# A change to a kernel

A Trainium2 kernel in raw Bass. Each change is traced through the code before it is run; then its result is given, and at the end why.

## The inputs

From the reference program:

~~~python
kernel_name = 'mk_perceiver_d1_seqx_r2_348fa1'
~~~

The reference program's inputs, by name, type and shape:

~~~text
x: float32 [32, 32, 512]
ctx_768: float32 [32, 257, 384]
L0_xattn_ln1_g: float32 [512]
L0_xattn_ln1_b: float32 [512]
L0_xattn_ln2_g: float32 [384]
L0_xattn_ln2_b: float32 [384]
L0_xattn_Wq: float32 [512, 512]
L0_xattn_bq: float32 [512]
L0_xattn_Wk: float32 [384, 512]
L0_xattn_bk: float32 [512]
L0_xattn_Wv: float32 [384, 512]
L0_xattn_bv: float32 [512]
L0_xattn_Wo: float32 [512, 512]
L0_xattn_bo: float32 [512]
L0_attn_Wq: float32 [512, 512]
L0_attn_bq: float32 [512]
L0_attn_Wk: float32 [512, 512]
L0_attn_bk: float32 [512]
L0_attn_Wv: float32 [512, 512]
L0_attn_bv: float32 [512]
L0_attn_Wo: float32 [512, 512]
L0_attn_bo: float32 [512]
L0_ffn_gate_w: float32 [8, 512]
L0_ffn_balance_bias: float32 [8]
L0_ffn_w1: float32 [8, 1024, 512]
L0_ffn_w2: float32 [8, 512, 1024]
~~~

## The kernel

This version passes the check below. Parts that the changes do not touch are left out, as marked.

~~~python
from contextlib import ExitStack
import numpy as np
import concourse.bass as bass
from concourse import mybir
F32 = mybir.dt.float32
F16 = mybir.dt.float16
I32 = mybir.dt.int32
U32 = mybir.dt.uint32
ALU = mybir.AluOpType
ACT = mybir.ActivationFunctionType
AX = mybir.AxisListType
ds = bass.ds
P = 128
B, L, D = 32, 32, 512
KEYS, DC = 257, 384
KC, CC = D // P, DC // P
TOK = B * L
TILES = TOK // P
PAIRS = TILES // 2
BT = P // L
HEADS, HD = 16, 32
E, EH = 8, 1024
# ... lines 23 to 30 left out
EXPERT = KC * EH + HC * D
# ... lines 32 to 37 left out
LOGIT_BANK = (4, 4, 6, 2)
COUNT_BANKS = ((0, 1), (0, 1), (0, 1))
CONST = {}
_at = 0
for _name, _width in (("ident", P), ("before", P), ("ones", P), ("cos", L), ("sin", L), ("left_mask", 60),
                      ("low", E * E), ("tile_no", 32), ("steps", 8)):
    CONST[_name] = slice(_at, _at + _width)
# ... lines 45 to 48 left out
for _name, _width in (("ln1_g", KC), ("ln1_b", KC), ("bq", KC), ("ln2_g", CC), ("ln2_b", CC), ("bk", KC), ("bv", KC),
                      ("sbq", KC), ("sbk", KC), ("sbv", KC)):
    COLS[_name] = slice(_at, _at + _width)
# ... lines 52 to 54 left out
ROWS = {"bo": slice(0, D), "sbo": slice(D, 2 * D), "balance": slice(2 * D, 2 * D + E)}
ROWS_W = 2 * D + E
SEMS = """const_in x_in0 x_in1 x_in left_in qk_in0 qk_in1 qk_in2 qk_in3 vo_weights_in self_qk_in self_vo_in
# ... lines 58 to 62 left out
qkb_ps qkb bias_const bias_const_ps left_bias bv_step m1_ps m1_hi m1_lo m2_ps m2_hi m2_lo bvo_ps bvo x1_hi x1_lo x2a_hi x2a_lo
cx_ve cx_rstd r_ps r_out
qk_ps qkT qb_ps q_bias sc_ps max_step sc_nb sc_exp sc_rinv sc_pm pT_ps pT cv_ps cv_raw cv cvT_ps y_ps x_new
# ... lines 66 to 68 left out
route rt_sel rt_cnt_ps rt_exp rt_slots rt_map zrow_fill zrow xs_zero rows_set scattered
xg_in0 xg_in1 fields xgT_ps xgT0 xgT turning h_ps h h_hi h_lo hT_ps0 hT_ps1 hT0 hT1 y2_ps y2 gate_parts gate idx scat added out_spare
ident16 finished staged w_hi w1_lo w2_lo""".split()
def program(nc, t_in, out):
    with ExitStack() as ctx:
# ... lines 74 to 79 left out
        bank = [ctx.enter_context(nc.psum_tensor(f"bank{i}", [P, 512], F32)) for i in range(8)]
# ... lines 81 to 89 left out
        ctx_region = sb("ctx_region", [P, 4 * BT * 2 * DC])
        ctxT_region = sb("ctxT_region", [P, 2 * CC * BT * KEYS])
        small = sb("small", [P, 600])
# ... lines 93 to 105 left out
        ident = const("ident")
        class Carve:
            def __init__(self, region, at, end):
                self.region, self.at, self.end = region, at, end
            def take(self, *shape):
                n = int(np.prod(shape))
                assert self.at + n <= self.end, (self.at, n, self.end)
                part = self.region[:, self.at:self.at + n]
                self.at += n
# ... lines 115 to 118 left out
                return part.rearrange(pattern, **dict(zip(names, shape)))
        c = Carve(wbuf, 0, EXPERT)
        m1, m2 = c.take(KC * DC), c.take(CC * D)
        m1 = m1.bitcast(F16).rearrange("p (a k d) -> p a k d", a=2, k=KC)
        m2 = m2.bitcast(F16).rearrange("p (a k d) -> p a k d", a=2, k=CC)
# ... lines 124 to 129 left out
        c = Carve(wbuf, KC * DC + CC * D, EXPERT)
# ... lines 131 to 140 left out
        x2a = c.take(CC * 2 * P).bitcast(F16).rearrange("p (a k t) -> p a k t", a=2, k=CC)
        ctx_n = ctx_region[:, :].rearrange("p (s b c d) -> p s b c d", s=4, b=BT, c=2)
        ctxT = ctxT_region[:, :].rearrange("p (t c b k) -> p t c b k", t=2, c=CC, b=BT)
        c = Carve(misc, 0, 3072)
        qkT = c.take(CC, 2 * P)
# ... lines 146 to 150 left out
        p_mask = c.take(2, B)
# ... lines 152 to 158 left out
        ve2, rstd2 = c.take(2), c.take(2)
# ... lines 160 to 162 left out
        cx_rstd = c.take(4, 8)
        l_stats, l_mv, l_ve, l_rstd = c.take(6), c.take(2), c.take(1), c.take(1)
        bias_terms, bias_total = c.take(KC), c.take(1)
        wk_sum, bv_total, cv_sum, cv_shift, q_shift = c.take(KC), c.take(KC), c.take(2), c.take(2), c.take(2)
        qk_bias = c.take(CC)
        ln2_g_scaled = c.take(CC)
        bias_of = c.take(KC + 1)
        bias16 = c.take(KC).bitcast(F16).rearrange("p (a k) -> p a k", a=2)
        q_bias = c.take(2)
# ... lines 172 to 174 left out
        neg_half = c.take(8)
        gates = c.take(2, 4)
        fields = c.take(2, 4)
        c = Carve(ctx_region, 0, 4 * BT * 2 * DC)
# ... lines 179 to 181 left out
        k_exp = c.take(KC, 2 * BT, 4, L)
        v = c.take(2, 2, D)
        xfT = c.take(KC, 2 * P)
        c = Carve(ctxT_region, 0, 2 * CC * BT * KEYS)
# ... lines 186 to 210 left out
        c = Carve(ctx_region, 0, 4 * BT * 2 * DC)
# ... lines 212 to 228 left out
        def _(sp):
            x_tiles = x[:, :].rearrange("p (t d) -> p t d", t=TILES)
            x_dram = t_in["x"].rearrange("(t p) d -> p t d", p=P)
            def load_w(w, name, sem):
                sp.dma_start(w, t_in[name].rearrange("(k p) e -> p k e", p=P)).then_inc(sem, 16)
            def load_ctx(tile):
                sp.dma_start(
                    ctx_n[:, tile % 4].rearrange("p b c d -> p b (c d)"),
                    t_in["ctx_768"][tile * BT:(tile + 1) * BT, 0:KEYS - 1, :].rearrange("b (p c) d -> p b (c d)", c=2),
                ).then_inc(ctx_in[tile % 4], 16)
            def load_expert(e, dst):
                for n in range(W_PIECES):
                    if e > 1:
                        sp.wait_ge((s["w1_lo"], s["w2_lo"])[n // 2], 2 * (e - 1) + n % 2 + 1)
                    piece = slice(n * PIECE, (n + 1) * PIECE)
                    sp.dma_start(dst[:, piece], t_in["experts"][e][:, piece]).then_inc(s["staged"], 16)
# ... lines 245 to 256 stand in the diff
            load_ctxT(0)
            load_ctxT(1)
            load_ctx(1)
            sp.dma_start(left_row[0:B, :], t_in["ctx_768"][:, KEYS - 1, :]).then_inc(s["left_in"], 16)
            load_w(wvT, "wvT", s["vo_weights_in"])
            load_w(wo, "wo", s["vo_weights_in"])
            sp.dma_start(x_tiles[:, 2:4], x_dram[:, 2:4]).then_inc(s["x_in1"], 16)
            load_ctx(2)
            sp.dma_start(rows[:, :], t_in["rows"]).then_inc(s["rows_in"], 16)
            sp.dma_start(token_no[:, :], t_in["token_no"]).then_inc(s["rows_in"], 16)
            load_ctx(3)
            sp.dma_start(x_tiles[:, 4:TILES], x_dram[:, 4:TILES]).then_inc(s["x_in"], 16)
            load_w(gate_w[:, :, :], "gate_wT", s["self_vo_in"])
            for pair in range(1, PAIRS):
                for t in range(2):
                    sp.wait_ge(s["sc_ps"], 2 * pair - 1 + t)
                    load_ctxT(2 * pair + t)
                if pair + 1 < PAIRS:
                    for t in range(2):
                        sp.wait_ge(s["cv_ps"], 2 * pair - 1 + t)
                        load_ctx(2 * pair + 2 + t)
                if pair == 2:
                    sp.wait_ge(s["qkb_ps"], 1)
# ... lines 280 to 283 left out
            sp.wait_ge(s["zrow"], 1)
            sp.dma_start(xs_dram.rearrange("(n p) r -> p n r", p=P),
                         zrow[:, None, :].to_broadcast([P, E * TILES + 1, ROW])).then_inc(s["xs_zero"], 16)
            sp.dma_start(out[TOK:TOK + P, :], zrow[:, 0:D]).then_inc(s["out_spare"], 16)
            sp.wait_ge(s["sv_ps"], TILES)
            load_expert(0, expert0)
            sp.wait_ge(s["z_ps"], TILES)
            for e in range(1, E):
                load_expert(e, stage)
            sp.wait_ge(s["out_init"], 16 * TILES)
            sp.wait_ge(s["finished"], 1)
        @block.tensor
        def _(pe):
            def transposes(dst, pieces, sem, identity=ident):
                at = 0
                for piece in pieces:
                    n = piece.shape[0]
                    last = nc.tensor.transpose(dst[0:piece.shape[1], at:at + n], piece, identity[0:n, 0:n])
                    at += n
                last.then_inc(sem, 1)
            def queries_T(pair):
                for t in range(2):
                    pe.wait_ge(s["ln2_out"], 2 * pair + t + 1)
                    for k in range(KC):
                        at = k % 2 * 256 + t * P
                        last = nc.tensor.transpose(bank[k // 2][:, at:at + P], xn[:, t, k * P:(k + 1) * P], ident)
                    last.then_inc(s["x1T_ps"], 1)
            for e in range(KC):
                pe.wait_ge(qk_in[e], 32)
                pe.wait_ge(s["folded"], e + 1)
                for d in range(KC):
                    mm = nc.tensor.matmul(bank[2 + d][:, 0:DC + 1], wqT[:, e, d * P:(d + 1) * P], wkT[:, e, 0:DC + 1],
                                          start=(e == 0), stop=(e == KC - 1))
                    if e == KC - 1:
                        mm.then_inc(s["m1_ps"], 1)
# ... lines 319 to 322 left out
            for k in range(CC):
                for e in range(KC):
                    mm = nc.tensor.matmul(bank[7][:, 256 + k:257 + k], wkT[:, e, k * P:(k + 1) * P], col("bq", e),
                                          start=(e == 0), stop=(e == KC - 1))
            mm.then_inc(s["qkb_ps"], 1)
            def roots_spread(pair):
                pe.wait_ge(s["x1T"], pair + 1)
                pe.wait_ge(s["cx_rstd"], 2 * pair + 2)
                if pair == 0:
# ... lines 332 to 344 stand in the diff
                pe.wait_ge(s["left_bias"], 1)
                nc.tensor.matmul(bank[5][:, 256:257], const("ones"), bias_total, start=True, stop=True)\
                    .then_inc(s["bias_const_ps"], 1)
                pe.wait_ge(s["left_bias"], 2)
                asked_bias(0)
            def join_values():
                pe.wait_ge(s["vo_weights_in"], 32)
# ... lines 352 to 365 stand in the diff
                mm.then_inc(s["bvo_ps"], 1)
            def asked(pair):
                pe.wait_ge(s["x1_lo"], pair + 1)
                if pair == 0:
                    pe.wait_ge(s["m1_lo"], KC)
                elif pair > 1:
                    pe.wait_ge(s["x_new"], 2 * pair - 2)
                for d in range(CC):
                    if pair == 0 and d == 2:
                        pe.wait_ge(s["qkb"], 1)
                    for k in range(KC):
                        for w_part, x_part in PASSES:
                            mm = nc.tensor.matmul(bank[6 + d // 2][:, d % 2 * 256:d % 2 * 256 + 256],
                                                  m1[:, w_part, k, d * P:(d + 1) * P], x1[:, x_part, k, :],
                                                  start=(k == 0 and w_part + x_part == 0), stop=(k == KC - 1 and w_part == 1))
                    if d == 1:
                        mm.then_inc(s["qk_ps"], 1)
                if pair:
                    asked_bias(pair)
                else:
                    mm.then_inc(s["qb_ps"], 1)
            def asked_bias(pair):
                for t in range(2):
                    for k in range(KC):
                        for x_part, b_part in PASSES:
                            mm = nc.tensor.matmul(bank[7][:, 256 + t:257 + t], x1[:, x_part, k, t * P:(t + 1) * P],
                                                  bias16[:, b_part, k:k + 1], start=(k == 0 and x_part + b_part == 0),
                                                  stop=(k == KC - 1 and x_part == 1))
                mm.then_inc(s["qb_ps"], 1)
            def context_scores(pair):
# ... lines 396 to 398 left out
                for t in range(2):
                    pe.wait_ge(ctxT_in[t], 16 * (pair + 1))
                    for k in range(CC):
                        for b in range(BT):
                            mm = nc.tensor.matmul(bank[2 + t][b * L:(b + 1) * L, 0:KEYS],
                                                  qkT[:, k, t * P + b * L:t * P + (b + 1) * L], ctxT[:, t, k, b, :],
                                                  start=(k == 0), stop=(k == CC - 1), tile_position=(0, b * L),
                                                  skip_group_check=True)
                    mm.then_inc(s["sc_ps"], 1)
# ... lines 408 to 411 left out
            def context_sums(pair):
                for t in range(2):
                    tile = 2 * pair + t
                    pe.wait_ge(s["pT"], 2 * tile + 2)
                    nc.tensor.matmul(bank[2 + t][:, 0:DC], p_left[0:B, t, :], left_row[0:B, :], start=True, stop=False,
                                     skip_group_check=True)
                    for c2 in range(2):
                        for b in range(BT):
                            at = c2 * P + b * L
                            mm = nc.tensor.matmul(bank[2 + t][b * L:(b + 1) * L, 0:DC], pT[:, t, at:at + L],
                                                  ctx_n[:, tile % 4, b, c2, :], start=False, stop=(c2 == 1),
                                                  tile_position=(0, b * L), skip_group_check=True)
                    mm.then_inc(s["cv_ps"], 1)
            def sums_T(pair):
                for t in range(2):
                    pe.wait_ge(s["cv"], 2 * pair + t + 1)
                    transposes(bank[4 + t], [cv[:, t, k * P:(k + 1) * P] for k in range(CC)], s["cvT_ps"])
            def context_result(pair):
                pe.wait_ge(s["x2a_lo"], 2 * pair + 2)
                pe.wait_ge(s["q_bias"], min(pair + 2, PAIRS))
                if pair == 0:
                    pe.wait_ge(s["bvo"], 3)
                for t in range(2):
                    nc.tensor.matmul(bank[6 + t][:, :], two_rows[:, :], bo16[:, :], start=True, stop=False)
                    for k in range(CC):
                        for x_part, w_part in PASSES:
                            mm = nc.tensor.matmul(bank[6 + t][:, :], x2a[:, x_part, k, t * P:(t + 1) * P], m2[:, w_part, k, :],
                                                  start=False, stop=(k == CC - 1 and x_part == 1))
                    mm.then_inc(s["y_ps"], 1)
# ... lines 441 to 444 left out
            def by_channel(n, first, sem):
                pe.wait_ge(s["sw_lo"], n + 1)
                w = self_weights[n][1]
                for e in range(KC):
                    for k in range(KC):
                        for w_part, x_part in PASSES:
                            mm = nc.tensor.matmul(bank[first + e // 2][:, e % 2 * 256:e % 2 * 256 + 256],
                                                  w[w_part][:, k, e * P:(e + 1) * P], xnT[:, x_part, k, :],
                                                  start=(k == 0 and w_part + x_part == 0), stop=(k == KC - 1 and w_part == 1))
                    if e % 2:
                        mm.then_inc(sem, 1)
# ... lines 456 to 462 left out
            def values(pair):
# ... lines 464 to 470 left out
                for t in range(2):
                    for k in range(KC):
                        for x_part, w_part in PASSES:
                            mm = nc.tensor.matmul(bank[6 + t][:, :], xnT[:, x_part, k, t * P:(t + 1) * P], swv16[w_part][:, k, :],
                                                  start=(k == 0 and x_part + w_part == 0), stop=(k == KC - 1 and x_part == 1))
                    mm.then_inc(s["sv_ps"], 1)
            def scores(pair):
                pe.wait_ge(s["rotated"], 2 * pair + 2 if pair else 1)
                pe.wait_ge(s["k_exp"], pair + 1)
                for t in range(2):
                    for c4 in range(KC):
                        for b in range(BT):
                            mm = nc.tensor.matmul(bank[t][b * L:(b + 1) * L, c4 * P:(c4 + 1) * P],
                                                  q_T[:, c4, t * P + b * L:t * P + (b + 1) * L],
                                                  k_exp[:, c4, t * BT + b, :, :].rearrange("p h l -> p (h l)"),
                                                  start=True, stop=True, tile_position=(0, b * L), skip_group_check=True)
                    mm.then_inc(s["ss_ps"], 1)
# ... lines 488 to 493 left out
            def attend(pair):
                if pair + 1 < PAIRS:
                    pe.wait_ge(s["sq"], 2 * pair + 4)
                for t in range(2):
                    pe.wait_ge(s["p_cols"], 2 * pair + t + 1)
                    pe.wait_ge(s["sv"], 2 * pair + t + 1)
                    for hd in range(HEADS):
                        at = hd % 4 * HD
                        mm = nc.tensor.matmul(bank[2 + t][at:at + HD, hd // 4 * P:(hd // 4 + 1) * P],
                                              v[:, pair % 2, t, hd * HD:(hd + 1) * HD], p_T[:, t, hd, :],
                                              start=True, stop=True, tile_position=(0, at), skip_group_check=True)
                    mm.then_inc(s["ao_ps"], 1)
# ... lines 506 to 515 left out
                for t in range(2):
# ... lines 517 to 522 left out
                    for k in range(KC):
                        mm = nc.tensor.matmul(bank[4 + t][:, :], ao[:, 1, t, k, :], swo16[:, 0, k, :],
                                              start=False, stop=(k == KC - 1))
                    mm.then_inc(s["sy_ps"], 1)
# ... lines 527 to 531 left out
            def logits(pair):
                if pair + 2 < PAIRS:
                    pe.wait_ge(s["sk"], 2 * pair + 6)
                for t in range(2):
                    pe.wait_ge(s["xfT"], 2 * pair + t + 1)
                    for k in range(KC):
                        mm = nc.tensor.matmul(bank[LOGIT_BANK[pair] + t][:, 0:E], xfT[:, k, t * P:(t + 1) * P], gate_w[:, k, :],
                                              start=(k == 0), stop=(k == KC - 1))
                    mm.then_inc(s["z_ps"], 1)
            asked(0)
            for pair in range(PAIRS):
# ... lines 543 to 550 left out
                if pair == 0:
                    pe.wait_ge(s["m2_lo"], CC)
                    pe.wait_ge(s["bvo"], 1)
                pe.wait_ge(s["r_out"], 2 * pair + 2)
# ... lines 555 to 601 left out
            def first_product(tile, b, expert, first=False):
                ready, at = expert
# ... lines 604 to 608 left out
                for half in range(2):
                    for k in range(KC):
                        for x_part, w_part in ((0, HIGH), (1, HIGH), (0, LOW)):
                            mm = nc.tensor.matmul(bank[half][:, :], xgT[:, b, x_part, k * P:(k + 1) * P],
                                                  w16[:, ds(at + (w_part + k * EH + half * 512), 512)],
                                                  start=(k == 0 and x_part + w_part == 0), stop=(k == KC - 1 and w_part == LOW))
                    mm.then_inc(s["h_ps"], 1)
# ... lines 616 to 619 left out
            def second_product(tile, b, expert):
                ready, at = expert
# ... lines 622 to 624 left out
                for k in range(HC):
                    for h_part, w_part in ((0, HIGH), (0, LOW), (1, HIGH)):
                        mm = nc.tensor.matmul(bank[5 + b][:, :], hT[b][:, h_part, k * P:(k + 1) * P],
                                              w16[:, ds(at + (w_part + W2_AT + k * D), D)],
                                              start=(k == 0 and h_part + w_part == 0), stop=(k == HC - 1 and h_part == 1))
                mm.then_inc(s["y2_ps"], 1)
# ... lines 631 to 634 left out
            with pe.Fori(0, (SLOT_TILES - 1) // 2) as i:
                with pe.If(i * 2 < last):
                    experts = experts_of(i * 2)
                    for u in (1, 2):
                        first_product(i * 2 + u, u % 2, experts[u])
                        second_product(i * 2 + (u - 1), (u - 1) % 2, experts[u - 1])
                        hidden_T(i * 2 + u)
# ... lines 642 to 647 stand in the diff
                    act.wait_ge(ps_sem, count + n + 1)
                    for i in range(2):
                        e = 2 * n + i
                        op = scaled(dst[:, e, :], bank[first + n][:, i * 256:i * 256 + 256], 1.0 / W_SCALE, col(bias, e))
                    op.then_inc(sem, 1)
            def scaled(dst, src_, scale, bias):
                return nc.scalar.activation(dst, src_, ACT.Identity, scale=scale, bias=bias)
# ... lines 655 to 661 left out
            def asked_out(pair):
                for k in range(CC):
# ... lines 664 to 671 left out
            def asked_bias_out():
                nc.scalar.activation(q_bias, bank[7][:, 256:258], ACT.Identity, bias=bias_of[:, KC:KC + 1]).then_inc(s["q_bias"], 1)
            def queries_scaled(pair):
                act.wait_ge(s["q_shift"], pair)
                act.wait_ge(s["x1T_ps"], 2 * pair)
                for t in range(2):
                    tile = 2 * pair + t
                    scaled(xn[:, t, :], x[:, tile * D:(tile + 1) * D], rstd2[:, t:t + 1], q_shift[:, t:t + 1]).then_inc(s["ln2_out"], 1)
            def roots_out(pair):
                for t in range(2):
                    act.wait_ge(s["r_ps"], 2 * pair + t + 1)
                    nc.scalar.copy(spread[:, t, 0:KEYS], bank[t][:, 0:KEYS]).then_inc(s["r_out"], 1)
# ... lines 684 to 694 left out
                nc.scalar.activation(self_weights[n][1][0], self_weights[n][0], ACT.Copy, scale=W_SCALE).then_inc(s["sw_hi"], 1)
            queries_out(0)
            for d in range(KC):
                act.wait_ge(s["m1_ps"], d + 1)
                nc.scalar.activation(m1[:, 0, d, :], bank[2 + d][:, 0:DC], ACT.Copy, scale=W_SCALE).then_inc(s["m1_hi"], 1)
            act.wait_ge(s["qkb"], 1)
            asked_out(0)
# ... lines 702 to 709 stand in the diff
                    nc.scalar.activation(probs[:, t, 0:KEYS], probs[:, t, 0:KEYS], ACT.Exp, bias=sc_nb[:, t:t + 1],
                                         scale=X_SCALE, accum_out=sc_sum[:, t:t + 1]).then_inc(s["sc_exp"], 1)
                if pair + 1 == PAIRS:
                    cut_self_high(0)
                if pair == 0:
                    for k in range(CC):
                        act.wait_ge(s["m2_ps"], k + 1)
                        nc.scalar.activation(m2[:, 0, k, :], bank[(6, 7, 0)[k]][:, :], ACT.Copy, scale=ln2_g_scaled[:, k:k + 1])\
                            .then_inc(s["m2_hi"], 1)
                if pair + 1 < PAIRS:
                    queries_out(pair + 1)
                else:
                    cut_self_high(1)
                for t in range(2):
                    tile = 2 * pair + t
# ... lines 725 to 733 left out
                if pair + 1 < PAIRS:
                    asked_out(pair + 1)
                    roots_out(pair + 1)
                else:
                    normalised_out(0)
                for t in range(2):
                    act.wait_ge(s["cvT_ps"], 2 * pair + t + 1)
                    nc.scalar.copy(x2a[:, 0, :, t * P:(t + 1) * P], bank[4 + t][:, 0:DC].rearrange("p (k t) -> p k t", k=CC))\
                        .then_inc(s["x2a_hi"], 1)
                if pair + 2 < PAIRS:
                    queries_scaled(pair + 2)
# ... lines 745 to 760 left out
            def gate_exp(n):
                lo, hi = ROUTED[n]
                act.wait_ge(s["z"], hi)
                nc.scalar.activation(sig[:, lo:hi], z[:, lo:hi], ACT.Exp, scale=-1.0).then_inc(s["rt_exp"], 1)
            def cut_high(src_, at, pieces, before):
                for n in pieces:
                    act.wait_ge(s["staged"], before + 16 * (n + 1))
                    nc.scalar.activation(w16[:, ds(at + (HIGH + n * PIECE), PIECE)], src_[:, n * PIECE:(n + 1) * PIECE],
# ... lines 769 to 773 left out
            def key_columns(pair):
                act.wait_ge(s["rotated"], 2 * pair + 1 if pair else 2)
                for r in range(4):
                    part = slice(r * HD, (r + 1) * HD)
                    op = nc.scalar.copy(k_exp[part, :, :, r, :], kbuf[part].rearrange("p (c b l) -> p c b l", c=KC, l=L))
                op.then_inc(s["k_exp"], 1)
            def probs_out(pair):
                for t in range(2):
                    act.wait_ge(s["s_pT"], 2 * pair + t + 1)
                    for b in range(BT):
                        part = slice(b * L, (b + 1) * L)
                        op = nc.scalar.copy(p_T[part, t, :, b * L:(b + 1) * L],
                                            soft_T[part, t, :].rearrange("p (h l) -> p h l", l=L))
# ... lines 787 to 795 left out
            for pair in range(PAIRS):
# ... lines 797 to 799 left out
                for t in range(2):
                    act.wait_ge(s["s_sub"], 2 * pair + t + 1)
                    nc.scalar.activation(soft[:, t, :], soft[:, t, :], ACT.Exp, scale=H_SCALE).then_inc(s["s_exp"], 1)
# ... lines 803 to 826 left out
            def cut_next_high(tile, pieces):
                new = act.value_load(map_i[0:1, 2, ds(tile, 1)], min_val=0, max_val=1)
                with act.If(new == 1):
                    ready = act.value_load(map_i[0:1, 0, ds(tile, 1)], min_val=1, max_val=E)
                    at = act.value_load(map_i[0:1, 1, ds(tile, 1)], min_val=0, max_val=2 * EXPERT)
                    cut_high(stage, at * -1 + 2 * EXPERT, pieces, ready * (16 * W_PIECES))
# ... lines 833 to 883 left out
        def _(dve):
            steps = {"norm_step": 0, "softmax_step": 0, "max_step": 0, "route": 0}
# ... lines 886 to 893 left out
                norm_mean(stats_, mv_, ve_, ve_sem, len(srcs))
            def norm_mean(stats_, mv_, ve_, ve_sem, n):
                for i in range(n):
                    count(nc.vector.bn_aggr(mv_[:, i, :], stats_[:, i, :]), "norm_step", wait=(i == n - 1))
                nc.vector.tensor_scalar(ve_, mv_[:, :, 1], EPS, None, ALU.add).then_inc(ve_sem, 1)
            def normalise(dst, src, mean, inverse):
                return nc.vector.tensor_scalar(dst, src, mean, inverse, ALU.subtract, ALU.mult)
# ... lines 901 to 907 stand in the diff
                           s["left_ve"])
            def ctx_stats(tile, parts=(0, 1)):
                u, part = tile % 2, ctx_n[:, tile % 4]
                pieces = [part[:, b, c2, :] for b in range(BT) for c2 in range(2)]
                if 0 in parts:
                    if tile > 1:
                        dve.wait_ge(s["cx_rstd"], tile - 1)
                    dve.wait_ge(ctx_in[tile % 4], 16 * (tile // 4 + 1))
                    for i in range(4):
                        count(nc.vector.bn_stats(cx_stats[:, u, i, :], pieces[i]), "norm_step", wait=False)
                if 1 in parts:
                    for i in range(4, 8):
                        count(nc.vector.bn_stats(cx_stats[:, u, i, :], pieces[i]), "norm_step", wait=(i == 7))
                    norm_mean(cx_stats[:, u], cx_mv[:, u], cx_ve[:, u], s["cx_ve"], 8)
            def fold(e):
                dve.wait_ge(qk_in[e], 32)
                key_w = wkT[:, e, 0:DC]
                count(nc.vector.scalar_tensor_tensor(unread[:, 0:DC + 1], wkT[:, e, 0:DC + 1], 1.0, ln2_b_row[:, 0:DC + 1], ALU.mult,
                                                     ALU.mult, accum_out=wkT[:, e, DC:DC + 1]), "norm_step")
                count(nc.vector.scalar_tensor_tensor(key_w, key_w, 1.0, ln2_g_row, ALU.mult, ALU.mult,
                                                     accum_out=wk_sum[:, e:e + 1]), "norm_step")
                nc.vector.scalar_tensor_tensor(key_w, wk_sum[:, e:e + 1].to_broadcast([P, DC]), -1.0 / DC, key_w, ALU.mult,
                                               ALU.add).then_inc(s["folded"], 1)
            def value_bias():
                dve.wait_ge(s["vo_weights_in"], 32)
                for e in range(KC):
                    nc.vector.scalar_tensor_tensor(unread[:, e * DC:(e + 1) * DC], wvT[:, e, :], 1.0, ln2_b_row[:, 0:DC], ALU.mult,
                                                   ALU.mult, accum_out=bv_total[:, e:e + 1]).then_inc(s["bv_step"], 1)
# ... lines 936 to 943 stand in the diff
                if pair:
                    dve.wait_ge(s["ln2_out"], 2 * pair)
                count(nc.vector.tensor_tensor(ve2, mv[:, :, 1], rstd, ALU.mult), "norm_step")
                count(nc.vector.tensor_tensor(ve2, ve2, rstd, ALU.mult), "norm_step")
                nc.vector.tensor_scalar(ve2, ve2, EPS, None, ALU.add).then_inc(s["ln2_ve"], 1)
            def query_root(pair):
                dve.wait_ge(s["ln2_rstd"], pair + 1)
                count(nc.vector.tensor_tensor(rstd2, rstd2, rstd, ALU.mult), "norm_step")
            def first_query_scale():
                query_root(0)
                for t in range(2):
                    normalise(xn[:, t, :], x_at(t), mv[:, t, 0:1], rstd2[:, t:t + 1]).then_inc(s["ln2_out"], 1)
            def query_shift(pair):
                query_root(pair)
                nc.vector.scalar_tensor_tensor(q_shift, mv[:, :, 0], -1.0, rstd2, ALU.mult, ALU.mult).then_inc(s["q_shift"], 1)
# ... lines 959 to 964 stand in the diff
                    tile = 2 * pair + t
                    one, of_keys = slice(t, t + 1), probs[:, t, 0:KEYS]
                    dve.wait_ge(s["r_out"], tile + 1)
                    dve.wait_ge(s["sc_ps"], tile + 1)
                    count(nc.vector.tensor_tensor(of_keys, bank[2 + t][:, 0:KEYS], spread[:, t, 0:KEYS], ALU.mult), "max_step")
                    count(nc.vector.tensor_reduce(sc_max[:, one], of_keys, AX.X, ALU.max), "max_step")
                    count(nc.vector.tensor_tensor(sc_u[:, one], sc_max[:, one], q_bias[:, one], ALU.add), "max_step")
                    nc.vector.tensor_scalar(sc_nb[:, one], q_bias[:, one], sc_u[:, one], X_SCALE, ALU.subtract, ALU.mult)\
                        .then_inc(s["sc_nb"], 1)
            def context_left_probs(pair):
                for t in range(2):
                    tile = 2 * pair + t
                    dve.wait_ge(s["sc_exp"], tile + 1)
                    at = CONST["left_mask"].start + 28 - BT * tile
                    nc.vector.tensor_scalar(p_mask[:, t, :], consts[:, at:at + B], probs[:, t, KEYS - 1:KEYS], None, ALU.mult)\
                        .then_inc(s["sc_pm"], 1)
                    nc.vector.reciprocal(sc_rinv[:, t:t + 1], sc_sum[:, t:t + 1]).then_inc(s["sc_rinv"], 1)
            def probs_scaled(pair):
                for t in range(2):
                    tile = 2 * pair + t
                    by_key = [P, 2, BT, L]
                    dve.wait_ge(s["left_rstd"], 1)
                    dve.wait_ge(s["cx_rstd"], tile + 1)
                    dve.wait_ge(s["pT_ps"], tile + 1)
                    nc.vector.tensor_tensor(pT[:, t, :].rearrange("p (c b q) -> p c b q", c=2, b=BT),
                                            bank[4 + t][:, 0:2 * P].rearrange("p (c b q) -> p c b q", c=2, b=BT),
                                            cx_rstd[:, tile % 4, :].rearrange("p (b c) -> p c b", c=2)[:, :, :, None].to_broadcast(by_key),
                                            ALU.mult).then_inc(s["pT"], 1)
                    nc.vector.tensor_scalar(p_left[0:B, t, :], bank[4 + t][0:B, 2 * P:3 * P], l_rstd[0:B, :], None, ALU.mult)\
# ... lines 994 to 1000 left out
            def sums_low(pair):
                for t in range(2):
                    dve.wait_ge(s["x2a_hi"], 2 * pair + t + 1)
                    tile_at = slice(t * P, (t + 1) * P)
                    nc.vector.tensor_tensor(x2a[:, 1, :, tile_at], bank[4 + t][:, 0:DC].rearrange("p (k t) -> p k t", k=CC),
                                            x2a[:, 0, :, tile_at], ALU.subtract).then_inc(s["x2a_lo"], 1)
# ... lines 1007 to 1019 left out
            def normalised_low(pair):
                for t in range(2):
                    dve.wait_ge(s["xnT"], 2 * pair + t + 1)
                    tile_at = slice(t * P, (t + 1) * P)
                    nc.vector.tensor_tensor(xnT[:, 1, :, tile_at], bank[t][:, :].rearrange("p (k t) -> p k t", k=KC),
                                            xnT[:, 0, :, tile_at], ALU.subtract).then_inc(s["xnT_lo"], 1)
            def cut_self_low(n):
# ... lines 1027 to 1039 stand in the diff
                                    ALU.add)
            nc.vector.tensor_copy(ident16[:, :], ident).then_inc(s["ident16"], 1)
            dve.wait_ge(s["cols_in"], 16)
            nc.vector.tensor_scalar(ln2_g_scaled, cols[:, COLS["ln2_g"]], W_SCALE, None, ALU.mult)
            dve.wait_ge(s["folded"], KC)
            count(nc.vector.tensor_tensor(bias_terms, cols[:, COLS["bq"]], wkT[:, :, DC], ALU.mult), "norm_step")
            queries_low(0)
            for d in range(KC):
                dve.wait_ge(s["m1_hi"], d + 1)
                nc.vector.scalar_tensor_tensor(m1[:, 1, d, :], bank[2 + d][:, 0:DC], W_SCALE, m1[:, 0, d, :], ALU.mult, ALU.subtract)\
                    .then_inc(s["m1_lo"], 1)
            dve.wait_ge(s["qkb_ps"], 1)
            nc.vector.tensor_copy(qk_bias, bank[7][:, 256:256 + CC]).then_inc(s["qkb"], 1)
            for d in range(KC):
                op = nc.vector.tensor_copy(bias_of[:, d:d + 1], bank[2 + d][:, DC:DC + 1])
            op.then_inc(s["qkb"], 1)
            nc.vector.tensor_reduce(bias_total, bias_terms, AX.X, ALU.add).then_inc(s["bias_const"], 1)
            dve.wait_ge(s["qkb"], 2)
            nc.vector.tensor_copy(bias16[:, 0, :], bias_of[:, 0:KC]).then_inc(s["left_bias"], 1)
# ... lines 1059 to 1083 stand in the diff
                    nc.vector.tensor_tensor(bo, bank[1][0:64, :], bo, ALU.add).then_inc(s["bvo"], 1)
                    dve.wait_ge(s["bvo"], 1)
                    nc.vector.tensor_scalar(bo16[:, :], bo, W_SCALE, None, ALU.mult).then_inc(s["bvo"], 1)
# ... lines 1087 to 1095 stand in the diff
                probs_scaled(pair)
                if pair + 1 < PAIRS:
                    ctx_stats(2 * pair + 3, (0,))
                    queries_low(pair + 1)
                    ctx_stats(2 * pair + 3, (1,))
                if pair + 2 < PAIRS:
                    query_second(pair + 2)
                    query_shift(pair + 2)
                    ctx_stats(2 * pair + 4)
# ... lines 1105 to 1115 left out
            def by_place(a):
                return a.rearrange("p (n l) -> p n l", l=L)
            table = [P, KC * 2 * BT, L]
            sin_t = const("sin")[:, None, :].to_broadcast(table)
            cos_t = const("cos")[:, None, :].to_broadcast(table)
# ... lines 1121 to 1140 left out
            def attended_low(pair):
                for t in range(2):
                    dve.wait_ge(s["ao_hi"], 2 * pair + t + 1)
                    for k in range(KC):
                        op = nc.vector.scalar_tensor_tensor(ao[:, 1, t, k, :], bank[2 + t][:, k * P:(k + 1) * P], col("sbv", k),
                                                            ao[:, 0, t, k, :], ALU.add, ALU.subtract)
                    op.then_inc(s["ao_lo"], 1)
            by_head = [P, HEADS, L]
            def softmax(pair):
                for t in range(2):
                    tile = 2 * pair + t
                    dve.wait_ge(s["ss_ps"], tile + 1)
                    scores = bank[t][:, :].rearrange("p (h l) -> p h l", l=L)
                    count(nc.vector.tensor_reduce(s_max[:, t, :], scores, AX.X, ALU.max), "softmax_step")
                    nc.vector.tensor_tensor(by_place(soft[:, t, :]), scores, s_max[:, t, :, None].to_broadcast(by_head),
                                            ALU.subtract).then_inc(s["s_sub"], 1)
                for t in range(2):
# ... lines 1158 to 1161 left out
                    count(nc.vector.tensor_tensor(by_place(soft[:, t, :]), by_place(soft[:, t, :]),
                                                  s_rinv[:, t, :, None].to_broadcast(by_head), ALU.mult), "softmax_step")
# ... lines 1164 to 1174 left out
                    count(nc.vector.bn_stats(stats[:, t, :], x_at(tile)), "norm_step", wait=(t == 1))
# ... lines 1176 to 1189 left out
            def then(op):
                count(op, "route")
            def choose(n):
                lo, hi = ROUTED[n]
                tiles, some = hi - lo, slice(lo, hi)
# ... lines 1195 to 1197 left out
                then(tt(more, z[:, some, None, :].to_broadcast(full), z[:, some, :, None].to_broadcast(full), ALU.is_gt))
                then(tt(same, z[:, some, None, :].to_broadcast(full), z[:, some, :, None].to_broadcast(full), ALU.is_equal))
                then(tt(same.rearrange("p t a b -> p t (a b)"), same.rearrange("p t a b -> p t (a b)"),
                        low[:, None, :].to_broadcast([P, tiles, E * E]), ALU.mult))
# ... lines 1202 to 1207 left out
                then(tt(picked[:, :, some], chosen[:, :, some],
                        const("tile_no")[:, None, None, 0:E].to_broadcast(by_choice), ALU.mult))
# ... lines 1210 to 1213 left out
                then(tt(picked[:, :, some], chosen[:, :, some], sig[:, None, some, :].to_broadcast(by_choice), ALU.mult))
# ... lines 1215 to 1218 left out
                then(tt(fields_at(some, C_G1), gate_of_token[:, :, some], gate_sum[:, None, some].to_broadcast([P, 2, tiles]), ALU.mult))
            def fields_at(some, first):
                return xf[:, some, first:first + 3:2].rearrange("p t n -> p n t")
            def place(n):
                lo, hi = ROUTED[n]
                within, whole = COUNT_BANKS[n]
                some = slice(lo, hi)
# ... lines 1226 to 1229 left out
                then(tt(picked[:, :, some], chosen[:, :, some], slot[:, None, some, :].to_broadcast([P, 2, hi - lo, E]), ALU.mult))
                then(nc.vector.tensor_reduce(slot_f[:, :, some], picked[:, :, some], AX.X, ALU.add))
                nc.vector.tensor_copy(slot_i[:, :, some], slot_f[:, :, some]).then_inc(s["rt_slots"], 1)
            def cut_low(src_, at, pieces, before):
                for n in pieces:
                    dve.wait_ge(s["w_hi"], before + (n + 1))
                    piece = slice(n * PIECE, (n + 1) * PIECE)
                    nc.vector.scalar_tensor_tensor(w16[:, ds(at + (LOW + n * PIECE), PIECE)], src_[:, piece], W_SCALE,
                                                   w16[:, ds(at + (HIGH + n * PIECE), PIECE)], ALU.mult, ALU.subtract)\
# ... lines 1239 to 1281 left out
            then(tt(total, base[:, TILES, :], base[:, 0, :], ALU.subtract))
            then(tt(over, total[:, :, None].to_broadcast([P, E, 8]), const("steps")[:, None, :].to_broadcast([P, E, 8]), ALU.is_gt))
            then(nc.vector.tensor_reduce(ntile, over, AX.X, ALU.add))
            then(ts(ntile, ntile, 1.0, None, ALU.add))
            then(tt(ends_tmp, ntile[:, None, :].to_broadcast([P, E, E]), low.rearrange("p (a b) -> p a b", a=E), ALU.mult))
# ... lines 1287 to 1289 left out
            then(tt(emap_cmp, ends[:, None, :].to_broadcast(by_tile), const("tile_no")[:, :, None].to_broadcast(by_tile), ALU.is_le))
# ... lines 1291 to 1293 left out
            then(tt(emap_cmp, emap_cmp, skipped[:, None, :].to_broadcast(by_tile), ALU.mult))
# ... lines 1295 to 1311 left out
            def cut_next_low(tile, pieces):
                new = dve.value_load(map_i[0:1, 2, ds(tile, 1)], min_val=0, max_val=1)
                with dve.If(new == 1):
                    ready = dve.value_load(map_i[0:1, 0, ds(tile, 1)], min_val=1, max_val=E)
                    at = dve.value_load(map_i[0:1, 1, ds(tile, 1)], min_val=0, max_val=2 * EXPERT)
                    cut_low(stage, at * -1 + 2 * EXPERT, pieces, ready * W_PIECES)
# ... lines 1318 to 1326 left out
            def cut_hidden(tile):
# ... lines 1328 to 1330 left out
                tt(h16[:, 1, :], h, h16[:, 0, :], ALU.subtract).then_inc(s["h_lo"], 1)
# ... lines 1332 to 1334 left out
            def gate_of(tile, b):
                expert = emap[:, ds(tile, 1)]
                field = {at: fields[:, b, at - C_G1:at - C_G1 + 1] for at in (C_G1, C_E1, C_G2, C_E2)}
# ... lines 1338 to 1365 left out
        def _(pool):
            def inverse_root(name, count, out_, in_, n, parts=P):
                pool.wait_ge(s[f"{name}_ve"], count)
                nc.gpsimd.tensor_tensor(out_, in_, neg_half[0:parts, 0:n], ALU.pow).then_inc(s[f"{name}_rstd"], 1)
            def x_at(tile):
                return x[:, tile * D:(tile + 1) * D]
            def ctx_root(tile):
                inverse_root("cx", tile + 1, cx_rstd[:, tile % 4], cx_ve[:, tile % 2], 8)
            pool.wait_ge(s["route"], 1)
            def query_roots(pair):
                inverse_root("ln1", pair + 1, rstd, ve, 2)
                inverse_root("ln2", pair + 1, rstd2, ve2, 2)
# ... lines 1378 to 1380 left out
            inverse_root("left", 1, l_rstd[0:B, :], l_ve[0:B, :], 1, B)
            query_roots(1)
            ctx_root(2)
            for pair in range(PAIRS):
# ... lines 1385 to 1388 left out
                if pair + 2 < PAIRS:
                    inverse_root("ln2", pair + 3, rstd2, ve2, 2)
# ... lines 1391 to 1401 left out
            def features_low(pair):
                for t in range(2):
                    tile = 2 * pair + t
                    pool.wait_ge(s["xf_hi"], tile + 1)
                    nc.gpsimd.tensor_tensor(xf16[:, tile, D:2 * D], ln4_n[:, t, :], xf16[:, tile, 0:D], ALU.subtract)\
# ... lines 1407 to 1465 left out
def constants():
    c = np.zeros((P, CONST_W), np.float32)
    p = np.arange(P)
    c[:, CONST["ident"]] = np.eye(P)
# ... lines 1470 to 1473 left out
    angle = theta[p % half][:, None] * np.arange(L, dtype=np.float32)[None, :]
    c[:, CONST["cos"]] = np.cos(angle)
    c[:, CONST["sin"]] = np.sin(angle) * np.where(p % HD < half, -1.0, 1.0)[:, None]
    c[:, CONST["left_mask"]] = np.arange(60)[None, :] - (B - BT) == p[:, None] // L
# ... lines 1478 to 1483 left out
def kernel(x, ctx_768, L0_xattn_ln1_g, L0_xattn_ln1_b, L0_xattn_ln2_g, L0_xattn_ln2_b, L0_xattn_Wq, L0_xattn_bq,
# ... lines 1485 to 1499 left out
    by_half = ctx[:, 0:KEYS - 1].reshape(B, P, 2, DC).transpose(0, 2, 1, 3).reshape(B, KEYS - 1, DC)
    ctxT = np.concatenate([by_half, ctx[:, KEYS - 1:KEYS]], 1).reshape(TILES, BT, KEYS, CC, P).transpose(0, 4, 3, 1, 2)
    ctxT = ctxT.reshape(TILES, P, CC * BT * KEYS)
# ... lines 1503 to 1517 left out
    t_in = {name: nc.dram_tensor(f"in_{name}", a.shape, mybir.dt.from_np(a.dtype), kind="ExternalInput").ap()
# ... lines 1519 to 1522 left out
    return result.results[0]["out"][0:TOK].reshape(B, L, D)
~~~

## The check

Each version is built for the chip and then run in the instruction-level simulator with its race detector on. The run must end, and the outputs must be finite and agree with the reference within bounds. A version can fail by a data race, a semaphore race, a deadlock, NaN or inf, wrong values, a read of memory that it has not written, or a refusal by the build. The simulator fills memory that was never written with NaN and refuses most reads of bytes that still belong to an earlier tile. The race detector takes semaphore waits and drains, with what follows from them, as order. Queue order serves between TensorE's matmuls and transposes, except in the row-tile case below; on another engine it does not order a compute instruction's write after an earlier compute instruction's read, whatever the distance. It also counts as data races, when nothing orders them, two engines on one PSUM bank and 32-partition quadrant, reads included; two matmuls from different row tiles of one tiling mode into one bank and quadrant; and two Pool instructions in which different Q7 cores both read or both write the same 16 partitions, the cores being counted from each operand's start partition. A wait on an engine's compute instruction covers its earlier compute instructions. Most reads of SBUF or PSUM bytes last written under another tensor's name are refused, padding included.

## Change 1, to the kernel above

~~~diff
--- before.py
+++ after.py
@@ -245,12 +245,13 @@
                     sp.wait_ge(s["staged"], 16 * (e * W_PIECES + n + 1))
             def load_ctxT(tile):
                 sp.dma_start(ctxT[:, tile % 2].rearrange("p c b k -> p (c b k)"), t_in["ctxT"][tile]).then_inc(ctxT_in[tile % 2], 16)
-            sp.dma_start(x_tiles[:, 0:2], x_dram[:, 0:2]).then_inc(s["x_in0"], 16)
             sp.dma_start(ln2_rows, t_in["ln2_rows"]).then_inc(s["ln2_in"], 16)
             for e in range(KC):
                 part = slice(e * P, (e + 1) * P)
                 sp.dma_start(wkT[:, e, :], t_in["wkT"][part, :]).then_inc(qk_in[e], 16)
                 sp.dma_start(wqT[:, e, :], t_in["wqT"][part, :]).then_inc(qk_in[e], 16)
+                if e == 0:
+                    sp.dma_start(x_tiles[:, 0:2], x_dram[:, 0:2]).then_inc(s["x_in0"], 16)
             sp.dma_start(cols[:, :], t_in["cols"]).then_inc(s["cols_in"], 16)
             sp.dma_start(consts[:, :], t_in["consts"]).then_inc(s["const_in"], 16)
             load_ctx(0)
@@ -332,13 +333,17 @@
                     pe.wait_ge(s["left_rstd"], 1)
                 for t in range(2):
                     tile = 2 * pair + t
+                    for c2 in range(2):
+                        for b in range(BT):
+                            i = 2 * b + c2
+                            nc.tensor.matmul(bank[t][b * L:(b + 1) * L, c2 * P:(c2 + 1) * P],
+                                             cx_rstd[:, tile % 4, i:i + 1].to_broadcast([P, L]), ident,
+                                             start=True, stop=True, tile_position=(0, b * L), skip_group_check=True)
                     for b in range(BT):
-                        rows_of, at = slice(b * L, (b + 1) * L), dict(start=True, stop=True, tile_position=(0, b * L), skip_group_check=True)
-                        for c2 in range(2):
-                            nc.tensor.matmul(bank[t][rows_of, c2 * P:(c2 + 1) * P],
-                                             cx_rstd[:, tile % 4, 2 * b + c2:2 * b + c2 + 1].to_broadcast([P, L]), ident, **at)
-                        mm = nc.tensor.matmul(bank[t][rows_of, KEYS - 1:KEYS],
-                                              ident[0:B, tile * BT + b:tile * BT + b + 1].to_broadcast([B, L]), l_rstd[0:B, :], **at)
+                        i = tile * BT + b
+                        mm = nc.tensor.matmul(bank[t][b * L:(b + 1) * L, KEYS - 1:KEYS],
+                                              ident[0:B, i:i + 1].to_broadcast([B, L]), l_rstd[0:B, :],
+                                              start=True, stop=True, tile_position=(0, b * L), skip_group_check=True)
                     mm.then_inc(s["r_ps"], 1)
             def first_asked_bias():
                 pe.wait_ge(s["bias_const"], 1)
@@ -352,14 +357,16 @@
                 for k in range(CC):
                     if k == 1:
                         pe.wait_ge(s["q_bias"], 1)
+                    if k == 2:
                         roots_spread(0)
-                    if k == 2:
-                        pe.wait_ge(s["r_out"], 2)
+                        join_biases()
                     for e in range(KC):
                         mm = nc.tensor.matmul(bank[(6, 7, 0)[k]][:, :], wvT[:, e, k * P:(k + 1) * P], wo[:, e, :],
                                               start=(e == 0), stop=(e == KC - 1))
                     mm.then_inc(s["m2_ps"], 1)
+            def join_biases():
                 pe.wait_ge(s["bv_step"], KC + 1)
+                pe.wait_ge(s["r_out"], 2)
                 for e in range(KC):
                     mm = nc.tensor.matmul(bank[1][:, :], bv_total[:, e:e + 1].to_broadcast([P, P]), wo[:, e, :],
                                           start=(e == 0), stop=(e == KC - 1))
@@ -642,6 +649,8 @@
             second_product(last, 0, experts_of(last)[0])
         @block.scalar
         def _(act):
+            act.wait_ge(s["route"], 1)
+            nc.scalar.activation(ve2, neg_half[:, 0:2], ACT.Exp)
             act.wait_ge(s["cols_in"], 16)
             def biased(dst, first, ps_sem, count, bias, sem):
                 for n in range(2):
@@ -702,8 +711,8 @@
             act.wait_ge(s["left_bias"], 3)
             act.wait_ge(s["qb_ps"], 2)
             asked_bias_out()
+            roots_out(0)
             queries_scaled(1)
-            roots_out(0)
             for pair in range(PAIRS):
                 for t in range(2):
                     act.wait_ge(s["sc_nb"], 2 * pair + t + 1)
@@ -901,7 +910,6 @@
             def x_at(tile):
                 return x[:, tile * D:(tile + 1) * D]
             count(nc.vector.memset(neg_half, -0.5), "route", wait=False)
-            dve.wait_ge(s["x_in0"], 16)
             def left_stats():
                 dve.wait_ge(s["left_in"], 16)
                 norm_stats([left_row[0:B, :]], l_stats[0:B, None, :], l_mv[0:B, None, :], l_ve[0:B, :],
@@ -936,8 +944,7 @@
                 dve.wait_ge(s["bv_step"], KC)
                 nc.vector.tensor_tensor(bv_total, bv_total, cols[:, COLS["bv"]], ALU.add).then_inc(s["bv_step"], 1)
             def query_stats(pair):
-                if pair:
-                    dve.wait_ge((s["x_in1"], s["x_in"])[pair > 1], 16)
+                dve.wait_ge((s["x_in0"], s["x_in1"], s["x_in"])[min(pair, 2)], 16)
                 norm_stats([x_at(2 * pair), x_at(2 * pair + 1)], stats, mv, ve, s["ln1_ve"])
             def query_second(pair):
                 dve.wait_ge(s["ln1_rstd"], pair + 1)
@@ -959,6 +966,10 @@
             def queries_low(pair):
                 dve.wait_ge(s["x1_hi"], pair + 1)
                 nc.vector.tensor_tensor(x1[:, 1], x1T, x1[:, 0], ALU.subtract).then_inc(s["x1_lo"], 1)
+            def values_low(k):
+                dve.wait_ge(s["m2_hi"], k + 1)
+                nc.vector.scalar_tensor_tensor(m2[:, 1, k, :], bank[(6, 7, 0)[k]][:, :], ln2_g_scaled[:, k:k + 1], m2[:, 0, k, :],
+                                               ALU.mult, ALU.subtract).then_inc(s["m2_lo"], 1)
             def context_max(pair):
                 dve.wait_ge(s["q_bias"], pair + 1)
                 for t in range(2):
@@ -1027,13 +1038,13 @@
                 dve.wait_ge(s["sw_hi"], n + 1)
                 w, (high, low_part) = self_weights[n]
                 nc.vector.scalar_tensor_tensor(low_part, w, W_SCALE, high, ALU.mult, ALU.subtract).then_inc(s["sw_lo"], 1)
-            query_stats(0)
             dve.wait_ge(s["ln2_in"], 16)
             fold(0)
+            query_stats(0)
+            fold(1)
             query_second(0)
-            fold(1)
+            fold(2)
             first_query_scale()
-            fold(2)
             fold(3)
             dve.wait_ge(s["const_in"], 16)
             nc.vector.tensor_tensor(two_rows[:, :], ident[0:64, 0:1].to_broadcast([64, P]), ident[0:64, 32:33].to_broadcast([64, P]),
@@ -1059,25 +1070,22 @@
             dve.wait_ge(s["left_bias"], 1)
             nc.vector.tensor_tensor(bias16[:, 1, :], bias_of[:, 0:KC], bias16[:, 0, :], ALU.subtract).then_inc(s["left_bias"], 1)
             ctx_stats(0)
+            ctx_stats(1)
+            left_stats()
             dve.wait_ge(s["bias_const_ps"], 1)
             nc.vector.tensor_copy(bias_of[:, KC:KC + 1], bank[5][:, 256:257]).then_inc(s["left_bias"], 1)
-            ctx_stats(1)
-            left_stats()
+            value_bias()
             query_stats(1)
-            value_bias()
-            query_second(1)
-            query_shift(1)
             for pair in range(PAIRS):
                 if pair:
                     sums_low(pair - 1)
                 context_max(pair)
                 context_left_probs(pair)
                 if pair == 0:
-                    for k in range(CC):
-                        dve.wait_ge(s["m2_hi"], k + 1)
-                        nc.vector.scalar_tensor_tensor(m2[:, 1, k, :], bank[(6, 7, 0)[k]][:, :], ln2_g_scaled[:, k:k + 1], m2[:, 0, k, :],
-                                                       ALU.mult, ALU.subtract).then_inc(s["m2_lo"], 1)
-                    ctx_stats(2)
+                    query_second(1)
+                    query_shift(1)
+                    ctx_stats(2, (0,))
+                    values_low(0)
                     dve.wait_ge(s["rows_in"], 32)
                     dve.wait_ge(s["bvo_ps"], 1)
                     bo = row("bo")[0:64, :]
@@ -1087,9 +1095,13 @@
                     dve.wait_ge(s["bvo"], 2)
                     nc.vector.scalar_tensor_tensor(bo16[32:64, :], row("bo")[32:64, :], W_SCALE, bo16[32:64, :],
                                                    ALU.mult, ALU.subtract).then_inc(s["bvo"], 1)
+                    values_low(1)
+                    ctx_stats(2, (1,))
+                    query_stats(2)
+                    values_low(2)
                 if pair:
                     context_residual(pair - 1, (0,))
-                if pair + 2 < PAIRS:
+                if pair and pair + 2 < PAIRS:
                     query_stats(pair + 2)
                 if pair:
                     context_residual(pair - 1, (1,))
~~~

### Trace

1. The diff, hunk by hunk.
- SP: the load of `x_tiles[:, 0:2]` (`x_in0`) moves behind the e = 0 weight pieces.
- PE `roots_spread`: the column matmuls come first and the `KEYS - 1` matmuls second, on `bank[t]`, with `r_ps`.
- PE `join_values`: `roots_spread(0)` moves to k == 2. A new `join_biases` holds the `bank[1]` product and the waits `bv_step`, `r_out`.
- ACT: new `act.wait_ge(s["route"], 1)` and an Exp from `neg_half[:, 0:2]` into `ve2`.
- ACT: `roots_out(0)` goes before `queries_scaled(1)`.
- DVE: the `x_in0` wait moves into `query_stats`, and `values_low(k)` becomes a function.
- DVE start: `query_stats(0)` follows `fold(0)`, and `query_second(0)` follows `fold(1)`.
- DVE later: `query_second(1)` and `query_shift(1)` move into the pair 0 body. `ctx_stats(2)` is split, `values_low` is spread out, and `query_stats(2)` moves.

2. SP move. `qk_in[e]` still gets 32 per e and `x_in0` still gets 16. The reader `query_stats(0)` now evaluates `(x_in0, x_in1, x_in)[min(0, 2)]`, so it waits for `x_in0` at 16. Pairs 1 and 2 select `x_in1` and `x_in`. `first_query_scale` reads tiles 0 and 1 later on the same engine, behind that wait. The load is covered.

3. `roots_spread`. For t = 0, b = 0..3 and c2 = 0, 1 the outputs are partitions 32b..32b+31 and columns 0:128 and 128:256. The last column, 256, is written by the second loop. Every matmul has `start=True`, and `first_mm` clears bits but no data, as the Trainium skill's PSUM page states. Nothing accumulates on these columns, so the new order keeps the values. Row tiles: the column matmuls use K = 128, while the `KEYS - 1` matmuls read `ident[0:B]`, K = 32, at tile row 0. Both kinds and their positions `(0, b * L)` existed before, and every one starts in row tile 0. The final `mm` carries `r_ps`, and TensorE matmuls complete in program order.

4. `join_values`. k = 0 writes bank 6, and k = 1 writes bank 7 after `q_bias` >= 1. At k = 2 PE runs `roots_spread(0)` into banks 0 and 1, then `join_biases`, which waits for `bv_step` >= 5 and `r_out` >= 2 before it overwrites bank 1. Bank 0 is overwritten by k = 2 after the same `r_out` wait. ACT's reads of banks 0 and 1 are therefore closed before reuse. `bv_step` gets 4 from `value_bias` plus 1, which is 5. On DVE `value_bias()` precedes `context_max(0)`, and `ctx_stats(0)` and `ctx_stats(1)` precede it, so `cx_rstd` >= 2 can be met.

5. The new ACT instruction: `nc.scalar.activation(ve2, neg_half[:, 0:2], ACT.Exp)`. Who wrote `neg_half`? DVE's memset did, counted on `route`, and ACT waits for `route` >= 1, so the read is ordered and written. The operands are SBUF fp32, legal for ScalarE, and exp(-0.5) is finite. The remaining side is the destination. `ve2` is a `c.take(2)` of `misc`, and it is a live buffer.
Its other writers are in `query_second`:
`count(nc.vector.tensor_tensor(ve2, mv[:, :, 1], rstd, ALU.mult), "norm_step")` and the two operations after it. Pool reads it in `inverse_root("ln2", ...)`.

6. Is ACT's write ordered with DVE's first write of `ve2`? The activation has no `then_inc`. A later ACT increment would cover it if DVE waited for one. DVE's path to `query_second(0)` is the memset, `ln2_in`, `qk_in[0]`, `x_in0`, its own `norm_step` waits, `qk_in[1]`, then `ln1_rstd` >= 1. The inputs before `ln1_rstd` come from DVE itself and from DMAs, and `ln1_rstd` comes from Pool, which waited for `route` and `ln1_ve`, both DVE's. The `if pair: dve.wait_ge(s["ln2_out"], 2 * pair)` is skipped at pair 0. No ACT increment enters this chain. The first DVE wait on an ACT semaphore is `x1_hi` in `queries_low(0)`, far behind.
In the other direction, ACT waits only for `route` >= 1 before its write, which says nothing of DVE's later writes. The write pair is unordered both ways.
Pool's read for `ln2_rstd` waits only for `ln2_ve` from DVE, so it is unordered with the ACT write as well. Typical timing may put the ACT write first, since DVE waits for DMAs, but timing is not a semaphore. The overlap is the same 2 columns on 128 partitions. This is a data race between the first instructions of the kernel.

7. ACT order before the loop is now `asked_bias_out()`, `roots_out(0)`, `queries_scaled(1)`. The last begins with `act.wait_ge(s["q_shift"], pair)`, hence `q_shift` >= 1. Who raises it? The printed increment is in `query_shift`, and its first call is `query_shift(1)`, now after `context_max(0)` and `context_left_probs(0)`. `context_left_probs(0)` waits for `sc_exp` >= 1. `sc_exp` is raised by the Exp inside ACT's pair loop, behind `queries_scaled(1)`. ACT waits for DVE's `q_shift` and DVE waits for ACT's `sc_exp`: a cycle on the printed lines. Before the change `query_shift(1)` ran ahead of the loop, which kept it open.

8. `values_low`. `m2_hi` is raised by ACT after its exps, and banks 6, 7, 0 are read in k order, each behind `m2_hi` >= k + 1. `ctx_stats(2, (0,))` waits for `cx_rstd` >= 1 and its part 1 follows later, with the same slot 0. `query_stats(2)` reuses `stats`, `mv` and `ve` after `query_shift(1)`, on DVE. With the condition `if pair and pair + 2 < PAIRS`, pair 0 does not repeat it and pair 1 still takes `query_stats(3)`. The count of `ln1_ve` stays one per pair.

9. Weighing. Two faults stand. The `ve2` write pair is unordered on every schedule and is met when DVE reaches `query_second(0)`, before m1 is even joined. The `q_shift` and `sc_exp` cycle is also certain, but the run reaches it only after the bias stage. With the detector active during the run, the expected first report is the data race on `ve2`. A hang is the second candidate, if that access went unreported.

Verdict before the run: it fails with a data race (chance of passing: 2 in 100).

### Result

The version failed with a data race.

~~~text
RaceCondition: Single-core race (core 0)
WRITE(small) without proper synchronization with prior op WRITE(small) which is Activation instruction #1, but this WRITE is only synchronized with Activation instructions through #0.
Prior Instruction I-2957 : ACT Activation wait:S[route]>=1 out=[dt.float32@small_set+20:[[600, 128], [1, 2]]] in=[dt.float32@small_set+416:[[600, 128], [1, 2]], 0, 1, 0] func=ActivationFunctionType.Exp 
Current Instruction I-3904 : DVE TensorTensor wait:S[ln1_rstd]>=1 out=[dt.float32@small_set+20:[[600, 128], [1, 2]]] in=[dt.float32@small_set+13:[[600, 128], [2, 2]], dt.float32@small_set+18:[[600, 128], [1, 2]]] op=AluOpType.mult  update:S[norm_step]++1
~~~

## Trying a fix

Steps 5 and 6 found this race: I-2957 is the new Exp, I-3904 the first `ve2` write. `q_bias` is ACT's own later output. Step 7's `q_shift`/`sc_exp` cycle needs curing too: `queries_scaled(1)` after ACT's pair 0 exps keeps DVE's new order.

~~~diff
--- before.py
+++ after.py
@@ -651,5 +651,5 @@
         def _(act):
             act.wait_ge(s["route"], 1)
-            nc.scalar.activation(ve2, neg_half[:, 0:2], ACT.Exp)
+            nc.scalar.activation(q_bias, neg_half[:, 0:2], ACT.Exp)
             act.wait_ge(s["cols_in"], 16)
             def biased(dst, first, ps_sem, count, bias, sem):
@@ -713,5 +713,4 @@
             asked_bias_out()
             roots_out(0)
-            queries_scaled(1)
             for pair in range(PAIRS):
                 for t in range(2):
@@ -726,4 +725,5 @@
                         nc.scalar.activation(m2[:, 0, k, :], bank[(6, 7, 0)[k]][:, :], ACT.Copy, scale=ln2_g_scaled[:, k:k + 1])\
                             .then_inc(s["m2_hi"], 1)
+                    queries_scaled(1)
                 if pair + 1 < PAIRS:
                     queries_out(pair + 1)
~~~

The real `q_bias` write waits for `left_bias` >= 3, which DVE raises after its wait for ACT's `x1_hi`, so the early Exp is ordered before it. `sc_exp` no longer waits for `q_shift`. The risk is the left-out place of `queries_T(1)`: it likely follows PE's waits for `m2_lo` and `bvo`, because it overwrites banks 0 and 1, so the later `ln2_out` should not stall it. Other left-out lines leave some doubt. Chance of passing: 84 in 100.

The patched version passed the check.

The run confirms that the patched version is free of the race and ends, so the place of `queries_T(1)` closes no cycle. That place is left out, so the forecast's guess that the call follows the `m2_lo` wait stays unchecked. The patch cures both faults and was not run on a chip. It gives up scaling pair 1's queries before the pair 0 exps: that work now follows the `m2_hi` copies. No run tested the move of `queries_scaled(1)` alone.

## Why change 1 failed

The deciding rule is in the check's text: semaphore waits and drains, with what follows from them, order instructions on different engines. Before the change no printed ACT line wrote `ve2`; DVE and Pool shared it through `ln2_ve` and `ln2_rstd`.

For the cycle, a wait can end only if its increment does not depend on an instruction behind that wait.

The Trainium skill's architecture page says the engines run in parallel and calls unsynced access to the same memory a real hazard. A late Exp could leave exp(-0.5) in `ve2` and spoil the query scale. DVE's wait for loads makes that order unlikely, and it was not run on a chip.

The trace in hindsight. The forecast of a data race was right. Step 6 decided it, by finding no ACT increment between the Exp and DVE's first write.

Step 5 is false in placing the buffer: "a `c.take(2)` of `misc`". The message puts it in `small`, at offset 20 with row length 600; the line that switches the carve is left out, so the step rested on a guess. The race does not depend on it.

Step 7's cycle holds on the printed lines. The failing run stopped at the race, so the hang was not run. The patched version lacks the cycle, since `queries_scaled(1)` now follows both pair 0 exps.

To carry over. When an added instruction writes a buffer that other engines use, list every other writer and reader of those bytes. For each, find the order, by a semaphore directly or through further waits, that puts it before or after the new instruction. When producer code moves behind a loop's first stage, check that its consumer does not still stand before the instruction that this stage waits for.
